# A change to a kernel

A Trainium2 kernel in raw Bass. Each change is traced through the code before it is run; then its result is given, and at the end why.

## The inputs

From the reference program:

~~~python
kernel_name = 'mk_adaln_d1_jaxref_r4_376f7b'
~~~

The reference program's inputs, by name, type and shape:

~~~text
L0_attn_x: float32 [1, 2048, 512]
L0_attn_Q_w: float32 [16, 512, 128]
L0_attn_Q_b: float32 [16, 128]
L0_attn_K_w: float32 [16, 512, 128]
L0_attn_K_b: float32 [16, 128]
L0_attn_V_w: float32 [16, 512, 128]
L0_attn_V_b: float32 [16, 128]
L0_attn_O_w: float32 [16, 128, 512]
L0_attn_O_b: float32 [512]
L0_ffn_Wr: float32 [512, 64]
L0_ffn_router_bias: float32 [64]
L0_ffn_Wg: float32 [64, 512, 128]
L0_ffn_Wu: float32 [64, 512, 128]
L0_ffn_Wd: float32 [64, 128, 512]
L0_ffn_Sg: float32 [2, 512, 512]
L0_ffn_Su: float32 [2, 512, 512]
L0_ffn_Sd: float32 [2, 512, 512]
L0_c: float32 [1, 512]
L0_wmod: float32 [512, 3072]
~~~

## The kernel

This version passes the check below. Parts that the changes do not touch are left out, as marked.

~~~python
from contextlib import ExitStack
import numpy as np
import concourse.bass as bass
from concourse import mybir
F32 = mybir.dt.float32
F32R = mybir.dt.float32r
BF16 = mybir.dt.bfloat16
F16 = mybir.dt.float16
I32 = mybir.dt.int32
U32 = mybir.dt.uint32
ALU = mybir.AluOpType
ACT = mybir.ActivationFunctionType
AX_X = mybir.AxisListType.X
P = 128
class SbufMap:
    def __init__(self, nc, at):
        self.nc, self.at = nc, at
    def place(self, name, shape, dtype):
        size = int(np.prod(shape[1:])) * (2 if dtype in (BF16, F16) else 4)
        t = self.nc.alloc_sbuf_tensor_at(name, list(shape), dtype, offset=self.at)
        self.at += (size + 31) // 32 * 32
        return t
def adaln_block(nc, x, Q_w, Q_b, K_w, K_b, V_w, V_b, O_w, O_b, Wr, router_bias, Wg, Wu, Wd, Sg, Su, Sd,
                c_in, wmod, out):
    _, S, D = x.shape
    H, _, DH = Q_w.shape
    E, _, HE = Wg.shape
    NS, _, HS = Sg.shape
    TOPK = 4
    CAP = 128
    NT = S // P
    DC = D // P
    QB = S // 512
    TB = 4
# ... lines 35 to 44 left out
    with ExitStack() as ctx:
        def sem(name):
            return ctx.enter_context(nc.semaphore(name))
        def bank(name):
            return ctx.enter_context(nc.psum_tensor(name, [P, 512], F32))
        STRIPS, GENS, PTS = 4, 3, 4
        PSCALE = 2.0 ** 14
        strip = [bank(f"strip{i}") for i in range(STRIPS)]
        gen = [bank(f"gen{i}") for i in range(GENS)]
        pv = bank("pv")
        base = (nc.sbuf_base + 63) // 64 * 64
        keep = SbufMap(nc, base)
        ident = keep.place("ident", [P, P], F32)
        causal = keep.place("causal", [P, TB * P], BF16)
        modT = keep.place("modT", [P, 6 * DC], F32)
        scale_a = keep.place("scale_a", [P, DC], F32)
        scale_b = keep.place("scale_b", [P, DC], F32)
        ga_bc = keep.place("ga_bc", [P, D], F32)
        gb_bc = keep.place("gb_bc", [P, D], F32)
        biasT = keep.place("biasT", [P, 3 * H], F32)
        bias_now = keep.place("bias_now", [P, 3], F32)
        LOGIT_UP, LOGIT_DOWN, BIAS_Q, BIAS_K, SIZE_V, BIAS_V, COLS = range(7)
        FAC_STEPS = 2
# ... lines 68 to 83 left out
        sc_col = keep.place("sc_col", [P, DC], F32)
# ... lines 85 to 90 left out
        hT_hi = a.place("hT_hi", [P, DC, S], F16)
        hT_lo = a.place("hT_lo", [P, DC, S], F16)
        w_abs = a.place("w_abs", [P, 3, DC, P], BF16)
# ... lines 94 to 96 left out
        w_sum = a.place("w_sum", [P, 3, P], BF16)
        h_rows = a.place("h_rows", [P, DC, P], BF16)
        most = a.place("most", [P, 3], F32)
        bound = a.place("bound", [P, 3], F32)
        fac = a.place("fac", [P, 3], F32)
        sizesT = a.place("sizesT", [P, 3 * H], F32)
        sizes_now = a.place("sizes_now", [P, 3], F32)
        ones_w = a.place("ones_w", [P, P], BF16)
        h_bound = a.place("h_bound", [P, DC], F32)
# ... lines 106 to 111 stand in the diff
        w_lo_t = [a.place(f"w{n}_lo", [P, DC, P], F16) for n in "qkv"]
        w_f = [a.place(f"w{n}_f", [P, DC, P], F32) for n in "qkv"]
        assert a.at == w_at + 6 * DC * P * 4
        raw = [a.place(f"w{n}_raw", [P, DC, P], F32) for n in "qkv"]
        kqv_at = a.at
        kT_hi = a.place("kT_hi", [P, S], F16)
# ... lines 118 to 123 stand in the diff
        at_f = a.place("at_f", [P, 512], F32)
        a.at += DC * P * 2
        exps_at = a.at
        exps = a.place("exps", [P, TB, S], F32)
        halves_at = a.at
        p_hi16 = a.place("p_hi16", [P, QB, TB, 512], F16)
        p_lo16 = a.place("p_lo16", [P, QB, TB, 512], F16)
        pT_at = a.at
# ... lines 132 to 146 stand in the diff
        AUS, AFS = 4, 2
        WOS = len(raw)
        assert H == QB * DC and D == 512
        wo = SbufMap(nc, hT_at).place("wo", [P, H, 2, D], F32R)
        assert hT_at + H * 2 * D * 4 <= w_at
# ... lines 152 to 171 left out
        EX = 4
# ... lines 173 to 237 left out
        r_tmp = [r.place(f"r_tmp{n}", [P, NT, TOPK], F32) for n in range(2)]
        iota_i = r.place("iota_i", [P, CAP], I32)
        iota_f = r.place("iota_f", [P, CAP], F32)
        assert r.at <= experts_end, (r.at, experts_end)
        gath = [SbufMap(nc, at).place(f"gath{i}", [P, TOPK, D], F32) for i, at in enumerate(
# ... lines 243 to 249 stand in the diff
        consts = sem("consts")
        c_step = sem("c_step")
        c_act = sem("c_act")
        mod_mm, mod_out = sem("mod_mm"), sem("mod_out")
# ... lines 254 to 258 left out
        ln_turned, ln_mod, ln_split = sem("ln_turned"), sem("ln_mod"), sem("ln_split")
        exps_clear = sem("exps_clear")
        w_step, w_split, bias_ready = sem("w_step"), sem("w_split"), sem("bias_ready")
        h_bounded, w_featured, abs_ready = sem("h_bounded"), sem("w_featured"), sem("abs_ready")
        sum_step, w_summed, w_bounds, bound_out = sem("sum_step"), sem("w_summed"), sem("w_bounds"), sem("bound_out")
        fac_step, fac_ready = sem("fac_step"), sem("fac_ready")
        cols_ready, at_scaled = sem("cols_ready"), sem("at_scaled")
        gen_done, gen_hi, gen_out = sem("gen_done"), sem("gen_hi"), sem("gen_out")
        strip_done, strip_out = sem("strip_done"), sem("strip_out")
# ... lines 268 to 308 left out
        def nth(kind, j, h):
            return h * NG + (G[kind, j] + 1)
# ... lines 311 to 338 left out
        TU = H // HH
# ... lines 340 to 348 left out
        EU = E // (len(MOE_CHUNKS) * QB)
# ... lines 350 to 358 left out
        SUMS = [strip[2], pv, gen[0], gen[1]]
# ... lines 360 to 371 left out
        def _(sp):
            def wait_alone(semaphore, value):
                sp.wait_ge(semaphore, value)
                sp.sem_inc(sp_waited, 1)
            sp.dma_start(c_col[:], c_in.rearrange("o (c p) -> p (o c)", p=P),
                         allow_slow_non_contiguous=True).then_inc(c_landed, 16)
            wm = wmod.rearrange("(c p) n -> p c n", p=P)
            xt = x.rearrange("o (t p) d -> p (o t) d", p=P)
            w_dram = [w.rearrange("h (c p) d -> h p c d", p=P) for w in (Q_w, K_w, V_w)]
            def load_x(b):
# ... lines 382 to 399 stand in the diff
                    sp.dma_start(raw[n][:], w_dram[n][bass.ds(h + 1, 1)].rearrange("o p c d -> (o p) c d")
                                 ).then_inc(raw_landed[n], 16)
            def turn_pair(h, j, r, g, part):
                rows = (p_hi16, p_lo16)[part][:, g, 2 * r:2 * r + 2, :].rearrange("p t c -> p (t c)")
                out = pT[:, slot_of(j, g), part, 2 * r:2 * r + 2].rearrange("p t k q -> p (t k) q")
                sp.dma_start_transpose(out, rows).then_inc(p_turned[slot_of(j, g)], 16)
# ... lines 406 to 424 left out
            def turn_values(h, j, ready):
                wait_alone(gen_out, nth("v", j, ready) + GENS)
# ... lines 427 to 434 left out
            def stage(h, j, prev, nxt):
                if j == 0:
                    turn_values(h, 0, h)
                turn_first_rows(h, j)
                turn_last_rows(h, j)
                if prev is not None:
                    store_at(*prev)
                if nxt is not None and nxt[1] > 1:
                    turn_values(*nxt, nxt[0])
# ... lines 444 to 579 left out
        def _(pool):
            steps = [0]
            def link(ins):
                steps[0] += 1
                ins.then_inc(pool_step, 1)
                pool.wait_ge(pool_step, steps[0])
            def wait_alone(semaphore, value):
                pool.wait_ge(semaphore, value)
                pool.sem_inc(pool_waited, 1)
# ... lines 589 to 596 left out
            nc.gpsimd.memset(ones_w[:], 1.0).then_inc(consts, 1)
            def ln_scales(base, b):
                pool.wait_ge(ln_stats, base + TB * b + TB)
                tiles = slice(TB * b, TB * b + TB)
                link(nc.gpsimd.tensor_scalar(veps[:, tiles], meanvar[:, tiles, 1], EPS, None, ALU.add))
                nc.gpsimd.tensor_tensor(rstd[:, tiles], veps[:, tiles], neghalf[:, tiles], ALU.pow
                                        ).then_inc(ln_rstd, 1)
            def ln_lo(b):
                for ch in range(DC):
                    pool.wait_ge(ln_mod, DC * b + ch + 1)
                    cols = slice(512 * b, 512 * b + 512)
                    nc.gpsimd.tensor_tensor(hT_lo[:, ch, cols], h_tmp[:, ch, :], hT_hi[:, ch, cols],
                                            ALU.subtract).then_inc(ln_split, 1)
            def by_feature(n):
                return nc.gpsimd.tensor_tensor(w_f[n][:], raw[n][:], h_bound[:].unsqueeze(2).to_broadcast([P, DC, P]),
                                               ALU.mult)
            def take_bias(h):
                for now, src in ((bias_now, biasT), (sizes_now, sizesT)):
                    rows = src[:].rearrange("p (n h) -> p n h", n=3)[:, :, bass.ds(h, 1)].rearrange("p n o -> p (n o)")
                    ins = nc.gpsimd.tensor_copy(now[:], rows)
                ins.then_inc(bias_ready, 1)
            def sizes_of_bias(out):
                return nc.gpsimd.tensor_tensor(out[:], ident[:].unsqueeze(1).to_broadcast([P, 3, P]),
                                               sizes_now[:].unsqueeze(2).to_broadcast([P, 3, P]), ALU.mult)
            def split(n, h):
# ... lines 622 to 630 stand in the diff
                for n in range(3):
                    wait_alone(raw_landed[n], h * 16 + 16)
                    by_feature(n).then_inc(w_featured, 1)
                wait_alone(fac_step, h * FAC_STEPS)
                take_bias(h)
                wait_alone(bias_ready, h + 1)
                wait_alone(w_summed, h)
# ... lines 638 to 685 stand in the diff
            split_weights(H - 1)
            for hd in range(H):
                pool.wait_ge(gen_done, nth("v", 0 if hd < H // 2 else QB - 1, H - 1))
                pool.wait_ge(wo_landed[hd % WOS], 16 * (hd // WOS + 1))
# ... lines 690 to 694 left out
            nc.gpsimd.tensor_tensor(gob[:], ga_bc[:], gob[:], ALU.mult).then_inc(gob_ready, 1)
            pool.wait_ge(gob_ready, 1)
            for i in range(NT):
                pool.wait_ge(xo_landed[i // TB], 16)
                nc.gpsimd.tensor_tensor(acc[:, i, :], acc[:, i, :], gob[:], ALU.add).then_inc(resid, 1)
# ... lines 700 to 738 left out
                        out=gath[t % GATHS][:, k, :], out_offset=None, in_=yb_dram,
                        in_offset=bass.IndirectOffsetOnAxis(ap=slot_u[:, t, k:k + 1], axis=0)
                    ).then_inc(g_landed[t % GATHS][k // 2], 16)
        @block.scalar
# ... lines 743 to 757 stand in the diff
                    act.wait_ge(w_featured, h * 3 + (n + 1))
                    ins = nc.scalar.activation(w_abs[:, n], w_f[n][:], ACT.Abs)
                ins.then_inc(abs_ready, 1)
            def gen_hi_of(kind, j, h):
                act.wait_ge(gen_done, nth(kind, j, h))
                src = bank_of(kind, j)
# ... lines 764 to 766 left out
                elif kind == "k":
                    ins = nc.scalar.activation(kT_hi[:, 512 * j:512 * j + 512], src[:], ACT.Identity,
                                               bias=cols_now[:, BIAS_K:BIAS_K + 1])
# ... lines 770 to 774 left out
            def exp_row(h, j, t):
                act.wait_ge(row_logits, h * NT + (TB * j + t + 1))
                row = exps[:, t, 0:(TB * j + t + 1) * P]
                nc.scalar.activation(row, row, ACT.Exp, bias=nbias[:, t:t + 1], scale=cols_now[:, LOGIT_UP:LOGIT_UP + 1],
                                     accum_out=rsum[:, t:t + 1]).then_inc(row_probs, 1)
            def probs_hi(h, j, prev, t):
                if t == 0 and prev is not None:
                    for g in range(min(j, prev[1]) + 1):
                        act.wait_ge(p_turned[slot_of(prev[1], g)], slot_turned(prev[1], g, prev[0]))
                act.wait_ge(rinv_ready, h * NT + (TB * j + t + 1))
                row = exps[:, t, 0:512 * (j + 1)].rearrange("p (g c) -> p g c", c=512)
                nc.scalar.activation(p_hi16[:, 0:j + 1, t, :], row, ACT.Copy, scale=rinv[:, t:t + 1]).then_inc(p_hi, 1)
# ... lines 787 to 792 left out
            def take_at_scale(h):
                act.wait_ge(cols_ready, h + 1)
                act.wait_ge(at_ready, h * QB + 1)
                nc.scalar.activation(at_scale[:], cols_now[:, SIZE_V:SIZE_V + 1], ACT.Copy, scale=1.0 / (H_TOP * PSCALE)
                                     ).then_inc(at_scaled, 1)
                nc.scalar.activation(at_bias[:], cols_now[:, BIAS_V:BIAS_V + 1], ACT.Copy).then_inc(at_scaled, 1)
            def stage(h, j, prev, nxt, ahead=None):
                exp_row(h, j, 0)
                exp_row(h, j, 1)
                if j == 0:
                    exp_row(h, j, 2)
# ... lines 804 to 811 stand in the diff
                    probs_hi(h, j, prev, 0)
                    probs_hi(h, j, prev, 1)
                    exp_row(h, j, 2)
                    exp_row(h, j, 3)
                    probs_hi(h, j, prev, 2)
# ... lines 817 to 822 left out
                elif nxt is not None:
# ... lines 824 to 827 left out
                    gen_hi_of("v", nxt[1], nxt[0])
            for n in range(3):
                act.wait_ge(raw_landed[n], 16)
                ins = nc.scalar.activation(w_abs[:, n], raw[n][:], ACT.Abs)
            ins.then_inc(abs_ready, 1)
# ... lines 833 to 846 stand in the diff
            for hh, j, prev, nxt in stages(H - 2, False):
                stage(hh, j, prev, nxt)
            for hh, j, prev, nxt in stages(H - 1, True)[0:2]:
                stage(hh, j, prev, nxt)
            def take_a(u):
# ... lines 852 to 857 left out
                nc.scalar.activation(a_hi[u % AUS][:], a_rows(u), ACT.Copy).then_inc(a_hi_ready, 1)
# ... lines 859 to 884 left out
            def ln2_mod(b, ch):
# ... lines 886 to 889 left out
                src = ln2_bank(b, ch)
# ... lines 891 to 951 left out
            for m, c in enumerate(MOE_CHUNKS):
                split_chunk_hi(c + 1)
                with act.Fori(0, QB) as b:
                    first = b * EU + m * QB * EU
# ... lines 956 to 968 left out
        def _(dve):
            steps = [0]
            def link(ins):
                steps[0] += 1
                ins.then_inc(dve_step, 1)
                dve.wait_ge(dve_step, steps[0])
# ... lines 975 to 978 left out
            nc.vector.tensor_copy(sc_bc[:], sc_col[:].unsqueeze(2).to_broadcast([P, DC, P])).then_inc(c_step, 1)
# ... lines 980 to 989 left out
            def ln_normalise(base, b, rows, dst):
                dve.wait_ge(ln_rstd, base // TB + b + 1)
                dve.wait_ge(ln_stats, base + TB * b + TB)
                for t in range(TB):
# ... lines 994 to 1013 stand in the diff
                if kind == "q":
                    ins = nc.vector.scalar_tensor_tensor(qT_lo[:], src[:], cols_now[:, BIAS_Q:BIAS_Q + 1], qT_hi[:], ALU.add,
                                                         ALU.subtract)
                elif kind == "k":
                    cols = slice(512 * j, 512 * j + 512)
                    ins = nc.vector.scalar_tensor_tensor(kT_lo[:, cols], src[:], cols_now[:, BIAS_K:BIAS_K + 1], kT_hi[:, cols],
                                                         ALU.add, ALU.subtract)
                else:
                    ins = nc.vector.tensor_tensor(vT16[:, 1, :], src[:], vT16[:, 0, :], ALU.subtract)
                ins.then_inc(gen_out, 1)
            def wait_alone(semaphore, value):
                dve.wait_ge(semaphore, value)
                dve.sem_inc(dve_waited, 1)
            def take_bounds(h, src):
                wait_alone(w_bounds, h + 1)
                nc.vector.tensor_reduce(most[:], src, AX_X, ALU.max).then_inc(bound_out, 1)
            def factors(h):
                wait_alone(bound_out, h + 1)
                nc.vector.tensor_scalar(bound[:], most[:], 1.0 / W_TOP, 1e-15, ALU.mult, ALU.add).then_inc(fac_step, 1)
                wait_alone(bias_ready, h + 1)
                nc.vector.tensor_copy(cols_next[:, BIAS_V:BIAS_V + 1], bias_now[:, 2:3])
                wait_alone(fac_step, h * FAC_STEPS + 1)
                wait_alone(w_split, h * 3)
                nc.vector.reciprocal(fac[:], bound[:]).then_inc(fac_ready, 1)
# ... lines 1038 to 1048 left out
            def score_row(h, j, t):
# ... lines 1050 to 1067 left out
            def row_inverse(h, j, t):
                n = h * NT + (TB * j + t + 1)
                dve.wait_ge(row_probs, n)
                nc.vector.tensor_scalar(rsum_small[:, t:t + 1], rsum[:, t:t + 1], 1.0 / PSCALE, None, ALU.mult
                                        ).then_inc(rsum_scaled, 1)
                dve.wait_ge(rsum_scaled, n)
                nc.vector.reciprocal(rinv[:, t:t + 1], rsum_small[:, t:t + 1]).then_inc(rinv_ready, 1)
            def probs_lo(h, j, t):
                dve.wait_ge(p_hi, h * NT + (TB * j + t + 1))
                row = exps[:, t, 0:512 * (j + 1)].rearrange("p (g c) -> p g c", c=512)
                nc.vector.scalar_tensor_tensor(p_lo16[:, 0:j + 1, t, :], row, rinv[:, t:t + 1], p_hi16[:, 0:j + 1, t, :],
                                               ALU.mult, ALU.subtract).then_inc(p_lo, 1)
            def stage(h, j, nxt, ahead=True):
# ... lines 1081 to 1103 left out
                        take_columns(h + 1)
                probs_lo(h, j, 2)
                probs_lo(h, j, 3)
                if nxt is not None:
                    hn, jn = nxt
# ... lines 1109 to 1118 stand in the diff
                    if jn in (0, 2):
                        gen_out_of("v", jn, hn)
            def ln_stat_of(b):
                dve.wait_ge(x_landed[b], 16)
                ln_stat(0, b, x_sb)
            bounds = strip[STRIPS - 1][:, 0:3 * P].rearrange("p (n d) -> p n d", n=3)
# ... lines 1125 to 1179 stand in the diff
            for hh, j, prev, nxt in stages(H - 2, False):
                stage(hh, j, nxt, ahead=False)
            for hh, j, prev, nxt in stages(H - 1, True)[0:2]:
                stage(hh, j, nxt)
            def ln2_lo(b, ch):
                dve.wait_ge(ln_mod, NT + DC * b + ch + 1)
                cols = slice(512 * b, 512 * b + 512)
                nc.vector.tensor_tensor(h2T_lo[:, ch, cols], h2_tmp[:], h2T_hi[:, ch, cols].bitcast(F32),
                                        ALU.subtract).then_inc(ln_split, 1)
# ... lines 1189 to 1194 left out
            def ln2_rows(b):
                if b >= 1:
                    dve.wait_ge(n2_stored, 16 * b)
                    dve.wait_ge(ln_turned, NT + DC * b)
# ... lines 1199 to 1395 left out
            for m, c in enumerate(MOE_CHUNKS):
                scale_chunk(c + 1)
                split_chunk_lo(c + 1)
                with dve.Fori(0, QB) as b:
                    first = b * EU + m * QB * EU
# ... lines 1401 to 1416 left out
            def combine_beside(step):
# ... lines 1418 to 1420 left out
                for t in COMBINE[step]:
# ... lines 1422 to 1426 left out
                    dve.sem_inc(combined, 1)
                    dve.sem_inc(gath_free, 1)
# ... lines 1429 to 1431 left out
            shared_units(UNIT_AFTER, OUT_AFTER, AFTER, GATE_UP_AFTER, {}, combine_beside)
        @block.tensor
        def _(pe):
            def matmul3(o, a_hi, a_lo, b_hi, b_lo, start, stop):
# ... lines 1436 to 1454 stand in the diff
                n = "qkv".index(kind)
                pe.wait_ge(gen_out, nth(kind, j, h))
                o = bank_of(kind, j)
                if kind == "q":
                    pe.wait_ge(ln_split, DC * (j + 1))
                if j == 0:
                    pe.wait_ge(w_split, h * 3 + (n + 1))
                for ch in range(DC):
                    cols = slice(512 * j, 512 * j + 512)
# ... lines 1464 to 1472 stand in the diff
                for n, (t, ch, w) in enumerate(score_units(j)):
                    u = strips_before(j) + n
                    if j == 1 and n == STRIPS - 1 and bounds:
                        pe.wait_ge(bound_out, h + 2)
                    pe.wait_ge(strip_out, h * NSTRIP + (u + 1))
                    o = strip[u % STRIPS]
                    rows, cols = slice(P * t, P * t + P), slice(512 * ch, 512 * ch + w)
                    last = matmul3(o[:, 0:w], qT_hi[:, rows], qT_lo[:, rows], kT_hi[:, cols], kT_lo[:, cols],
                                   True, True)
                    last.then_inc(strip_done, 1)
            def sum_values(h, j):
                pe.wait_ge(at_ready, h * QB + (j + 1))
                pe.wait_ge(v_turned, h * (16 * QB) + 16 * (j + 1))
                for g in range(j + 1):
                    slot = slot_of(j, g)
                    pe.wait_ge(p_turned[slot], slot_turned(j, g, h))
                    for kt in range(TB):
                        t0 = kt if g == j else 0
                        out = pv[:, P * t0:512].rearrange("p (t q) -> p t q", q=P)
                        last = matmul3(out, v16[:, g, 0, kt, :], v16[:, g, 1, kt, :], pT[:, slot, 0, t0:TB, kt, :],
                                       pT[:, slot, 1, t0:TB, kt, :], g == 0 and kt == 0, g == j and kt == TB - 1)
                    last.then_inc(pv_group, 1)
            def ln2_turn(b, ch):
# ... lines 1496 to 1498 left out
                if b == QB - 1 and ch >= 2:
                    pe.wait_ge(ln_mod, n - 1)
                for t in range(TB):
                    last = nc.tensor.transpose(ln2_bank(b, ch)[:, P * t:P * t + P], n2[:, 0, t, P * ch:P * ch + P],
                                               ident[:])
                last.then_inc(ln_turned, 1)
            def next_bounds(h):
                pe.wait_ge(strip_out, h * NSTRIP + (STRIPS + strips_before(1)))
                weight_bounds(h + 1, strip[STRIPS - 1])
            def stage(h, j, prev, nxt, bounds=True, ahead=True):
# ... lines 1509 to 1515 left out
                    sum_values(*prev)
                if nxt is not None:
                    hn, jn = nxt
                    if j > 0:
# ... lines 1520 to 1535 stand in the diff
                nc.tensor.matmul(gen[2][:, 0:3 * P].rearrange("p (n d) -> p n d", n=3), h_rows[:, ch, :],
                                 w_abs[:, :, ch, :], start=ch == 0, stop=False)
# ... lines 1538 to 1563 stand in the diff
            for hh, j, prev, nxt in stages(H - 2, False):
                stage(hh, j, prev, nxt, ahead=False)
            for hh, j, prev, nxt in stages(H - 1, True):
                stage(hh, j, prev, nxt, bounds=False)
            pe.wait_ge(gen_out, NG * H + GENS)
            for i in range(NT):
                if i == 2:
                    sum_values(H - 1, QB - 1)
                if i >= GENS:
                    pe.wait_ge(o_out, i - GENS + 1)
                for hd in range(H):
# ... lines 1575 to 1579 left out
                    last = matmul3(gen[i % GENS][:], a_hi[u % AUS][:, hd % HH, :], a_lo[u % AUS][:, hd % HH, :],
                                   wo_part(0, hd), wo_part(1, hd), hd == 0, hd == H - 1)
                    if hd % HH == HH - 1:
                        last.then_inc(a_used, 1)
                b = i // TB
                if i % TB == 0 and b >= 1:
                    if b == 1:
                        pe.wait_ge(strip_out, NSTRIP * H + STRIPS)
# ... lines 1588 to 1592 left out
            def logits(b):
# ... lines 1594 to 1599 left out
                for ch in range(DC):
                    last = matmul3(r_logitsT[b][0:E, :], wr_hi[:, ch, :], wr_lo[:, ch, :],
                                   h2T_hi[:, ch, cols], h2T_lo[:, ch, cols], ch == 0, ch == DC - 1)
                last.then_inc(logitsT_mm, 1)
            def turn_logits(b):
                pe.wait_ge(logitsT_out, QB if b >= 2 else b + 1)
                for t in range(TB):
                    at = E * (TB * (b % 2) + t)
# ... lines 1608 to 1750 left out
def kernel(**inputs):
# ... lines 1752 to 1755 left out
    for name in _INS:
        arr = np.ascontiguousarray(inputs[name])
        arrays[f"in_{name}"] = arr
        args.append(nc.dram_tensor(f"in_{name}", arr.shape, mybir.dt.from_np(arr.dtype), kind="ExternalInput").ap())
    shape = inputs["L0_attn_x"].shape
    args.append(nc.dram_tensor("out_y", shape, F32, kind="ExternalOutput").ap())
# ... lines 1762 to 1764 left out
~~~

## The check

Each version is built for the chip and then run in the instruction-level simulator with its race detector on. The run must end, and the outputs must be finite and agree with the reference within bounds. A version can fail by a data race, a semaphore race, a deadlock, NaN or inf, wrong values, a read of memory that it has not written, or a refusal by the build. The simulator fills memory that was never written with NaN and refuses most reads of bytes that still belong to an earlier tile.

## Change 1, to the kernel above

~~~diff
--- before.py
+++ after.py
@@ -106,6 +106,10 @@
         h_part = a.place("h_part", [P, DC], F32)
         mod_scale = a.place("mod_scale", [P, DC], F32)
         mod_shift = a.place("mod_shift", [P, DC], F32)
+        sc_bc = a.place("sc_bc", [P, DC, P], F32)
+        bias_rows = a.place("bias_rows", [3 * H, P], F32)
+        h_tmp = a.place("h_tmp", [P, DC, 512], F32)
+        n1 = [a.place("n1_0", [P, TB, D], F32)]
         assert a.at <= hT_at + 2 * DC * S * 4
         a.at = w_at = hT_at + 2 * DC * S * 4
         w_hi_t = [a.place(f"w{n}_hi", [P, DC, P], F16) for n in "qkv"]
@@ -118,6 +122,8 @@
         kT_lo = a.place("kT_lo", [P, S], F16)
         qT_hi = a.place("qT_hi", [P, 512], F16)
         qT_lo = a.place("qT_lo", [P, 512], F16)
+        n1.append(a.place("n1_1", [P, TB, D], F32))
+        assert a.at <= kqv_at + 2 * (S + 512) * 4
         a.at = v16_at = kqv_at + 2 * (S + 512) * 4
         v16 = a.place("v16", [P, QB, 2, TB, P], F16)
         vT16 = a.place("vT16", [P, 2, 512], F16)
@@ -132,15 +138,9 @@
         pT = a.place("pT", [P, PTS, 2, TB, TB, P], F16)
         spare_at = a.at
         assert a.at <= nc.sbuf_usable_end, a.at
-        pre = SbufMap(nc, exps_at)
-        n1 = pre.place("n1", [P, 2, TB, D], F32)
-        h_tmp = pre.place("h_tmp", [P, DC, 512], F32)
-        assert pre.at <= halves_at, pre.at
         pre = SbufMap(nc, halves_at)
-        wmod_sb = pre.place("wmod_sb", [P, DC, 3 * D], F32)
-        sc_bc = pre.place("sc_bc", [P, DC, P], F32)
-        mod_tmp = pre.place("mod_tmp", [P, 2, D], F32)
-        bias_rows = pre.place("bias_rows", [3 * H, P], F32)
+        wmod_a = pre.place("wmod_a", [P, DC, 2 * D], F32)
+        wmod_b = pre.place("wmod_b", [P, DC, 2 * D], F32)
         assert pre.at <= pT_at, pre.at
         x_sb = SbufMap(nc, pT_at).place("x_sb", [P, NT, D], F32)
         HH = TB
@@ -243,7 +243,7 @@
             (yb_at, xb_at, routed_experts_at, routed_experts_at + TOPK * D * 4))]
         assert EX >= TOPK and 3 * EX >= 2 * TOPK and len(gath) == GATHS
         c_landed = sem("c_landed")
-        mod_landed = [sem(f"mod_landed_{n}") for n in ("sa_ca", "ga", "sb_cb", "gb")]
+        mod_landed = [sem(f"mod_landed_{n}") for n in ("sa_ca", "sb_cb", "ga", "gb")]
         x_landed = [sem(f"x_landed{b}") for b in range(QB)]
         rows_landed, ob_landed = sem("rows_landed"), sem("ob_landed")
         raw_landed = [sem(f"raw_landed_{n}") for n in "qkv"]
@@ -382,18 +382,19 @@
                 sp.dma_start(x_sb[:, TB * b:TB * b + TB, :], xt[:, TB * b:TB * b + TB, :]).then_inc(x_landed[b], 16)
             for n, bias in enumerate((Q_b, K_b, V_b)):
                 sp.dma_start(bias_rows[H * n:H * n + H, :], bias).then_inc(rows_landed, 16)
-            sp.dma_start(wmod_sb[:, :, 0:2 * D], wm[:, :, 0:2 * D]).then_inc(mod_landed[0], 16)
+            sp.dma_start(wmod_a[:], wm[:, :, 0:2 * D]).then_inc(mod_landed[0], 16)
             load_x(0)
-            load_x(1)
             for n in range(3):
                 sp.dma_start(raw[n][:], w_dram[n][0]).then_inc(raw_landed[n], 16)
+            load_x(1)
+            sp.dma_start(wmod_b[:], wm[:, :, 3 * D:5 * D]).then_inc(mod_landed[1], 16)
             load_x(2)
             load_x(3)
-            sp.dma_start(wmod_sb[:, :, 2 * D:3 * D], wm[:, :, 2 * D:3 * D]).then_inc(mod_landed[1], 16)
             sp.wait_ge(mod_mm, 3)
-            sp.dma_start(wmod_sb[:, :, 0:2 * D], wm[:, :, 3 * D:5 * D]).then_inc(mod_landed[2], 16)
-            sp.wait_ge(mod_mm, 4)
-            sp.dma_start(wmod_sb[:, :, 2 * D:3 * D], wm[:, :, 5 * D:6 * D]).then_inc(mod_landed[3], 16)
+            for n, part in ((2, 2), (3, 5)):
+                sp.dma_start(wmod_a[:, :, (n - 2) * D:(n - 1) * D], wm[:, :, part * D:part * D + D]
+                             ).then_inc(mod_landed[n], 16)
+            sp.wait_ge(abs_ready, 1)
             def load_weights(h):
                 for n in range(3):
                     sp.wait_ge(w_featured, h * 3 + (n + 1))
@@ -622,9 +623,9 @@
                 wait_alone(fac_ready, h + 1)
                 nc.gpsimd.tensor_tensor(w_f[n][:], w_f[n][:], fac[:, n:n + 1].unsqueeze(2).to_broadcast([P, DC, P]), ALU.mult
                                         ).then_inc(w_step, 1)
-                wait_alone(w_step, h * 6 + (2 * n + 1))
+                wait_alone(w_step, h * 6 + (2 * n - 2))
                 nc.gpsimd.tensor_copy(w_hi_t[n][:], w_f[n][:]).then_inc(w_step, 1)
-                wait_alone(w_step, h * 6 + (2 * n + 2))
+                wait_alone(w_step, h * 6 + (2 * n - 1))
                 nc.gpsimd.tensor_tensor(w_lo_t[n][:], w_f[n][:], w_hi_t[n][:], ALU.subtract).then_inc(w_split, 1)
             def prepare(h):
                 wait_alone(w_split, h * 3)
@@ -638,48 +639,57 @@
                 sizes_of_bias(b_diag).then_inc(sum_step, 1)
                 wait_alone(abs_ready, h + 1)
                 nc.gpsimd.tensor_tensor(w_pair[:], w_abs[:, :, 0:2, :], w_abs[:, :, 2:4, :], ALU.add).then_inc(sum_step, 1)
-                wait_alone(sum_step, h * 3 - 1)
+                wait_alone(sum_step, h * 3 - 4)
                 nc.gpsimd.tensor_tensor(w_one[:], w_pair[:, :, 0, :], w_pair[:, :, 1, :], ALU.add).then_inc(sum_step, 1)
-                wait_alone(sum_step, h * 3)
+                wait_alone(sum_step, h * 3 - 3)
                 wait_alone(w_bounds, h)
                 nc.gpsimd.tensor_tensor(w_sum[:], w_one[:], b_diag[:], ALU.add).then_inc(w_summed, 1)
             def split_weights(h):
                 wait_alone(gen_done, nth("v", QB - 1, h - 1))
                 for n in range(3):
                     split(n, h)
+            def clear_above(t):
+                rows = exps[:, t, :].rearrange("p (j c) -> p j c", j=QB)[:, :, (t + 1) * P:]
+                nc.gpsimd.memset(rows, 0.0).then_inc(exps_clear, 1)
+            for t in range(TB - 1):
+                clear_above(t)
             pool.wait_ge(consts, 4)
             ln_scales(0, 0)
             pool.wait_ge(mod_out, 1)
             take_bias(0)
             pool.wait_ge(bias_ready, 1)
             sizes_of_bias(w_sum).then_inc(w_summed, 1)
-            ln_scales(0, 1)
             pool.wait_ge(h_bounded, 1)
-            def first_weights(n):
+            for n in range(3):
                 pool.wait_ge(raw_landed[n], 16)
                 by_feature(n).then_inc(w_featured, 1)
-                pool.wait_ge(w_featured, n + 1)
-            first_weights(0)
-            split(0, 0)
             ln_lo(0)
-            first_weights(1)
-            split(1, 0)
-            first_weights(2)
+            ln_scales(0, 1)
             ln_scales(0, 2)
+            ln_lo(1)
+            pool.wait_ge(w_split, 3)
+            for n in range(3):
+                pool.wait_ge(raw_landed[n], 32)
+                by_feature(n).then_inc(w_featured, 1)
+            pool.wait_ge(fac_step, FAC_STEPS)
+            take_bias(1)
+            pool.wait_ge(bias_ready, 2)
+            pool.wait_ge(w_bounds, 1)
+            sizes_of_bias(w_sum).then_inc(w_summed, 1)
             ln_scales(0, 3)
-            ln_lo(1)
-            split(2, 0)
             ln_lo(2)
-            def clear_above(t):
-                rows = exps[:, t, :].rearrange("p (j c) -> p j c", j=QB)[:, :, (t + 1) * P:]
-                nc.gpsimd.memset(rows, 0.0).then_inc(exps_clear, 1)
-            pool.wait_ge(ln_turned, NT)
-            clear_above(0)
-            clear_above(1)
             ln_lo(3)
+            def gate(rows):
+                sign, size = h_tmp[:, 0, :], h_tmp[:, 1, :]
+                link(nc.gpsimd.tensor_scalar(sign, rows, 0.0, 2.0, ALU.is_ge, ALU.mult))
+                link(nc.gpsimd.tensor_scalar(sign, sign, -1.0, None, ALU.add))
+                link(nc.gpsimd.tensor_tensor(size, sign, rows, ALU.mult))
+                link(nc.gpsimd.tensor_scalar(size, size, 0.25, None, ALU.max))
+                link(nc.gpsimd.tensor_tensor(rows, sign, size, ALU.mult))
             pool.wait_ge(ln_split, NT)
-            clear_above(2)
-            prepare(1)
+            pool.wait_ge(mod_out, 5)
+            gate(ga_bc[:])
+            gate(gb_bc[:])
             with pool.Fori(0, H - 2) as h:
                 split_weights(h + 1)
                 prepare(h + 2)
@@ -743,15 +753,21 @@
         def _(act):
             act.wait_ge(c_landed, 16)
             nc.scalar.activation(c_exp[:], c_col[:], ACT.Exp, scale=-1.0).then_inc(c_act, 1)
-            def ln_modulate(b):
-                for ch in range(DC):
-                    act.wait_ge(ln_turned, DC * b + ch + 1)
-                    if b >= 1:
-                        act.wait_ge(ln_split, DC * (b - 1) + ch + 1)
-                    nc.scalar.activation(hT_hi[:, ch, 512 * b:512 * b + 512], strip[ch][:], ACT.Identity,
-                                         bias=mod_shift[:, ch:ch + 1], scale=mod_scale[:, ch:ch + 1])
-                    nc.scalar.activation(h_tmp[:, ch, :], strip[ch][:], ACT.Identity,
-                                         bias=mod_shift[:, ch:ch + 1], scale=mod_scale[:, ch:ch + 1]).then_inc(ln_mod, 1)
+            def ln_modulate(b, ch):
+                act.wait_ge(ln_turned, DC * b + ch + 1)
+                if b >= 1:
+                    act.wait_ge(ln_split, DC * (b - 1) + ch + 1)
+                nc.scalar.activation(hT_hi[:, ch, 512 * b:512 * b + 512], strip[ch][:], ACT.Identity,
+                                     bias=mod_shift[:, ch:ch + 1], scale=mod_scale[:, ch:ch + 1])
+                nc.scalar.activation(h_tmp[:, ch, :], strip[ch][:], ACT.Identity,
+                                     bias=mod_shift[:, ch:ch + 1], scale=mod_scale[:, ch:ch + 1]).then_inc(ln_mod, 1)
+            def first_hi(n):
+                act.wait_ge(w_featured, n + 1)
+                act.wait_ge(fac_ready, 1)
+                nc.scalar.activation(w_hi_t[n][:], w_f[n][:], ACT.Copy, scale=fac[:, n:n + 1]).then_inc(w_step, 1)
+            def take_gate(n):
+                act.wait_ge(mod_mm, 6 + n)
+                nc.scalar.activation((ga_bc, gb_bc)[n][:], (pv, gen[2])[n][:], ACT.Copy).then_inc(mod_out, 1)
             def weight_sizes(h):
                 act.wait_ge(w_summed, h)
                 for n in range(3):
@@ -804,8 +820,6 @@
                     exp_row(h, j, 3)
                     gen_hi_of("q", nxt[1], nxt[0])
                     gen_hi_of("k", nxt[1], nxt[0])
-                    if prev is None:
-                        weight_sizes(ahead)
                     for t in range(TB):
                         probs_hi(h, j, prev, t)
                 else:
@@ -833,14 +847,33 @@
             act.sem_inc(at_ready, 1)
             act.sem_inc(at_stored, 16)
             act.wait_ge(mod_out, 2)
-            ln_modulate(0)
-            ln_modulate(1)
+            for ch in range(DC):
+                ln_modulate(0, ch)
+                if ch < 3:
+                    first_hi(ch)
             gen_hi_of("q", 0, 0)
-            ln_modulate(2)
+            ln_modulate(1, 0)
+            ln_modulate(1, 1)
             gen_hi_of("k", 0, 0)
-            ln_modulate(3)
+            ln_modulate(1, 2)
+            ln_modulate(1, 3)
             gen_hi_of("v", 0, 0)
-            stage(0, 0, None, (0, 1), 1)
+            for t in range(TB):
+                exp_row(0, 0, t)
+            take_gate(0)
+            take_gate(1)
+            for ch in range(DC):
+                ln_modulate(2, ch)
+            gen_hi_of("q", 1, 0)
+            gen_hi_of("k", 1, 0)
+            act.wait_ge(w_bounds, 1)
+            weight_sizes(1)
+            for ch in range(DC):
+                ln_modulate(3, ch)
+            for t in range(TB):
+                probs_hi(0, 0, None, t)
+            take_at_scale(0)
+            gen_hi_of("v", 1, 0)
             with act.Fori(0, H - 2) as h:
                 for hh, j, prev, nxt in stages(h, False):
                     stage(hh, j, prev, nxt, h + 2)
@@ -994,20 +1027,6 @@
                     i = TB * b + t
                     nc.vector.tensor_scalar(dst[:, t, :], rows[:, i, :], meanvar[:, i, 0:1], rstd[:, i:i + 1],
                                             ALU.subtract, ALU.mult).then_inc(ln_norm, 1)
-            def columns(first, src):
-                tmp = mod_tmp[:, 0, :].rearrange("p (c d) -> p c d", c=DC)
-                link(nc.vector.tensor_tensor(tmp, src[:].rearrange("p (c d) -> p c d", c=DC),
-                                             ident[:].unsqueeze(1).to_broadcast([P, DC, P]), ALU.mult))
-                link(nc.vector.tensor_reduce(modT[:, first:first + DC], tmp, AX_X, ALU.add))
-            def scale_of(first, dst):
-                link(nc.vector.tensor_scalar(dst[:], modT[:, first:first + DC], 1.0, None, ALU.add))
-                dve.sem_inc(mod_out, 1)
-            def gate(src, dst):
-                link(nc.vector.tensor_scalar(mod_tmp[:, 0, :], src, 0.0, 2.0, ALU.is_ge, ALU.mult))
-                link(nc.vector.scalar_tensor_tensor(mod_tmp[:, 1, :], mod_tmp[:, 0, :], -1.0, src, ALU.add, ALU.mult))
-                link(nc.vector.tensor_scalar(mod_tmp[:, 1, :], mod_tmp[:, 1, :], 0.25, None, ALU.max))
-                link(nc.vector.scalar_tensor_tensor(dst[:], mod_tmp[:, 0, :], -1.0, mod_tmp[:, 1, :], ALU.add,
-                                                    ALU.mult))
             def gen_out_of(kind, j, h):
                 src = bank_of(kind, j)
                 dve.wait_ge(gen_hi, nth(kind, j, h))
@@ -1109,10 +1128,6 @@
                     if j > 0:
                         gen_out_of("q", jn, hn)
                         gen_out_of("k", jn, hn)
-                    if isinstance(h, int) and h == 0 and j == 0:
-                        dve.wait_ge(mod_mm, 7)
-                        gate(pv[:], gb_bc)
-                        dve.sem_inc(mod_out, 1)
                     if j == 0 and ahead:
                         take_bounds(h + 1, bounds)
                         factors(h + 1)
@@ -1125,55 +1140,66 @@
             def normalise_x(b):
                 if b >= 2:
                     dve.wait_ge(ln_turned, DC * (b - 2) + DC)
-                ln_normalise(0, b, x_sb, n1[:, b % 2])
+                ln_normalise(0, b, x_sb, n1[b % 2])
             dve.wait_ge(mod_mm, 1)
             link(nc.vector.tensor_copy(biasT[:], pv[:, 0:3 * H]))
             nc.vector.scalar_tensor_tensor(sizesT[:], biasT[:], -1.0, biasT[:], ALU.mult, ALU.max).then_inc(mod_out, 1)
             ln_stat_of(0)
-            ln_stat_of(1)
-            normalise_x(0)
-            dve.wait_ge(mod_mm, 2)
-            columns(0, gen[0])
             dve.wait_ge(mod_mm, 3)
-            columns(DC, gen[1])
+            link(nc.vector.tensor_copy(modT[:, 0:2 * DC], gen[0][:, 0:2 * DC]))
             link(nc.vector.tensor_scalar(scale_a[:], modT[:, DC:2 * DC], 1.0, None, ALU.add))
             link(nc.vector.scalar_tensor_tensor(h_most[:], scale_a[:], -1.0, scale_a[:], ALU.mult, ALU.max))
             link(nc.vector.scalar_tensor_tensor(shift_most[:], modT[:, 0:DC], -1.0, modT[:, 0:DC], ALU.mult, ALU.max))
             link(nc.vector.scalar_tensor_tensor(h_bound[:], h_most[:], float(D) ** 0.5, shift_most[:], ALU.mult, ALU.add))
             link(nc.vector.tensor_scalar(h_bound[:], h_bound[:], 1e-30, None, ALU.max))
+            nc.vector.tensor_copy(h_rows[:], h_bound[:].unsqueeze(2).to_broadcast([P, DC, P])).then_inc(h_bounded, 1)
+            normalise_x(0)
             link(nc.vector.reciprocal(h_part[:], h_bound[:]))
             nc.vector.scalar_tensor_tensor(mod_scale[:], h_part[:], H_TOP, scale_a[:], ALU.mult, ALU.mult)
             link(nc.vector.scalar_tensor_tensor(mod_shift[:], h_part[:], H_TOP, modT[:, 0:DC], ALU.mult, ALU.mult))
             dve.sem_inc(mod_out, 1)
-            nc.vector.tensor_copy(h_rows[:], h_bound[:].unsqueeze(2).to_broadcast([P, DC, P])).then_inc(h_bounded, 1)
             dve.sem_inc(gen_out, GENS)
             dve.sem_inc(at_scaled, 2)
             take_bounds(0, gen[2][:, 0:3 * P].rearrange("p (n d) -> p n d", n=3))
-            normalise_x(1)
             factors(0)
             take_columns(0)
+            ln_stat_of(1)
+            def first_lo(n):
+                dve.wait_ge(w_step, n + 1)
+                nc.vector.scalar_tensor_tensor(w_lo_t[n][:], w_f[n][:], fac[:, n:n + 1], w_hi_t[n][:], ALU.mult,
+                                               ALU.subtract).then_inc(w_split, 1)
+            first_lo(0)
+            first_lo(1)
+            first_lo(2)
+            dve.wait_ge(mod_mm, 5)
+            link(nc.vector.tensor_copy(modT[:, 3 * DC:5 * DC], gen[1][:, 0:2 * DC]))
+            link(nc.vector.tensor_scalar(scale_b[:], modT[:, 4 * DC:5 * DC], 1.0, None, ALU.add))
+            dve.sem_inc(mod_out, 1)
+            normalise_x(1)
+            gen_out_of("q", 0, 0)
             ln_stat_of(2)
-            ln_stat_of(3)
+            gen_out_of("k", 0, 0)
             normalise_x(2)
-            gen_out_of("q", 0, 0)
-            normalise_x(3)
-            dve.wait_ge(mod_mm, 4)
-            gate(pv[:], ga_bc)
-            dve.sem_inc(mod_out, 1)
-            dve.wait_ge(mod_mm, 5)
-            columns(3 * DC, gen[2])
-            dve.sem_inc(mod_out, 1)
-            dve.wait_ge(mod_mm, 6)
-            columns(4 * DC, pv)
-            scale_of(4 * DC, scale_b)
-            gen_out_of("k", 0, 0)
             gen_out_of("v", 0, 0)
-            dve.wait_ge(mod_out, 5)
-            dve.wait_ge(ln_split, NT)
             dve.wait_ge(exps_clear, TB - 1)
             dve.sem_inc(strip_out, STRIPS)
             dve.sem_inc(pv_group, GROUPS)
-            stage(0, 0, (0, 1))
+            score_row(0, 0, 0)
+            score_row(0, 0, 1)
+            row_inverse(0, 0, 0)
+            score_row(0, 0, 2)
+            row_inverse(0, 0, 1)
+            score_row(0, 0, 3)
+            row_inverse(0, 0, 2)
+            row_inverse(0, 0, 3)
+            ln_stat_of(3)
+            gen_out_of("q", 1, 0)
+            normalise_x(3)
+            gen_out_of("k", 1, 0)
+            for t in range(TB):
+                probs_lo(0, 0, t)
+            take_bounds(1, pv[:, 0:3 * P].rearrange("p (n d) -> p n d", n=3))
+            factors(1)
             with dve.Fori(0, H - 2) as h:
                 for hh, j, prev, nxt in stages(h, False):
                     stage(hh, j, nxt)
@@ -1436,19 +1462,26 @@
                 nc.tensor.matmul(o, a_hi, b_hi, start=start, stop=False)
                 nc.tensor.matmul(o, a_hi, b_lo, start=False, stop=False)
                 return nc.tensor.matmul(o, a_lo, b_hi, start=False, stop=stop)
-            def mod_rows(o, part):
+            def mod_rows(o, rows):
                 for ch in range(DC):
-                    last = nc.tensor.matmul(o[:], sc_bc[:, ch, :], wmod_sb[:, ch, part * D:part * D + D],
-                                            start=ch == 0, stop=ch == DC - 1)
+                    last = nc.tensor.matmul(o[:], sc_bc[:, ch, :], rows[:, ch, :], start=ch == 0, stop=ch == DC - 1)
+                last.then_inc(mod_mm, 1)
+            def mod_columns(o, rows):
+                for m in range(DC):
+                    for ch in range(DC):
+                        last = nc.tensor.matmul(o[:, m:m + 1], rows[:, ch, P * m:P * m + P], sc_col[:, ch:ch + 1],
+                                                start=ch == 0, stop=ch == DC - 1)
                 last.then_inc(mod_mm, 1)
             def ln_turn(b):
                 for ch in range(DC):
                     if b >= 1:
                         pe.wait_ge(ln_mod, DC * (b - 1) + ch + 1)
+                    if b == 2:
+                        pe.wait_ge(strip_out, STRIPS + ch + 1)
                     for t in range(TB):
                         if ch == 0:
                             pe.wait_ge(ln_norm, TB * b + t + 1)
-                        last = nc.tensor.transpose(strip[ch][:, P * t:P * t + P], n1[:, b % 2, t, P * ch:P * ch + P],
+                        last = nc.tensor.transpose(strip[ch][:, P * t:P * t + P], n1[b % 2][:, t, P * ch:P * ch + P],
                                                    ident[:])
                     last.then_inc(ln_turned, 1)
             def project(kind, j, h):
@@ -1464,9 +1497,9 @@
                     last = matmul3(o[:], w_hi_t[n][:, ch, :], w_lo_t[n][:, ch, :],
                                    hT_hi[:, ch, cols], hT_lo[:, ch, cols], ch == 0, ch == DC - 1)
                 last.then_inc(gen_done, 1)
-            def weight_bounds(h, o):
+            def weight_bounds(h, o, start=True):
                 pe.wait_ge(w_summed, h + 1)
-                nc.tensor.matmul(o[:, 0:3 * P], ones_w[:], w_sum[:].rearrange("p n d -> p (n d)"), start=True, stop=True
+                nc.tensor.matmul(o[:, 0:3 * P], ones_w[:], w_sum[:].rearrange("p n d -> p (n d)"), start=start, stop=True
                                  ).then_inc(w_bounds, 1)
             def score(h, j, bounds=True):
                 pe.wait_ge(gen_out, nth("k", j, h) + GENS)
@@ -1520,16 +1553,13 @@
                         project("q", jn, hn)
                         project("k", jn, hn)
                     project("v", jn, hn)
-                if prev is None:
-                    next_bounds(h)
             pe.wait_ge(consts, 4)
             pe.wait_ge(rows_landed, 48)
             nc.tensor.transpose(pv[:, 0:3 * H], bias_rows[:], ident[0:3 * H, 0:3 * H]).then_inc(mod_mm, 1)
             pe.wait_ge(c_step, 1)
             pe.wait_ge(mod_landed[0], 16)
-            mod_rows(gen[0], 0)
-            mod_rows(gen[1], 1)
-            ln_turn(0)
+            mod_columns(gen[0][:, 0:DC], wmod_a[:, :, 0:D])
+            mod_columns(gen[0][:, DC:2 * DC], wmod_a[:, :, D:2 * D])
             pe.wait_ge(h_bounded, 1)
             pe.wait_ge(abs_ready, 1)
             for ch in range(DC):
@@ -1538,26 +1568,36 @@
             pe.wait_ge(w_summed, 1)
             nc.tensor.matmul(gen[2][:, 0:3 * P], ones_w[:], w_sum[:].rearrange("p n d -> p (n d)"), start=False,
                              stop=True).then_inc(w_bounds, 1)
+            ln_turn(0)
             pe.wait_ge(mod_landed[1], 16)
+            mod_columns(gen[1][:, 0:DC], wmod_b[:, :, 0:D])
+            mod_columns(gen[1][:, DC:2 * DC], wmod_b[:, :, D:2 * D])
+            project("q", 0, 0)
+            ln_turn(1)
+            pe.wait_ge(mod_out, 3)
+            project("k", 0, 0)
+            project("v", 0, 0)
+            pe.wait_ge(ln_mod, 2 * DC)
+            score(0, 0)
+            pe.wait_ge(mod_landed[2], 16)
             pe.wait_ge(mod_out, 1)
-            mod_rows(pv, 2)
-            ln_turn(1)
-            project("q", 0, 0)
+            mod_rows(pv, wmod_a[:, :, 0:D])
+            project("q", 1, 0)
+            pe.wait_ge(mod_landed[3], 16)
+            pe.wait_ge(gen_out, nth("v", 0, 0) + GENS)
+            mod_rows(gen[2], wmod_a[:, :, D:2 * D])
+            project("k", 1, 0)
             ln_turn(2)
-            project("k", 0, 0)
-            pe.wait_ge(mod_landed[2], 16)
-            pe.wait_ge(bound_out, 1)
-            mod_rows(gen[2], 0)
+            pe.wait_ge(mod_out, 5)
+            project("v", 1, 0)
             ln_turn(3)
-            pe.wait_ge(mod_out, 3)
-            mod_rows(pv, 1)
-            pe.wait_ge(mod_out, 4)
-            project("v", 0, 0)
-            pe.wait_ge(mod_landed[3], 16)
-            pe.wait_ge(mod_out, 5)
-            mod_rows(pv, 2)
-            stage(0, 0, None, (0, 1))
-            pe.wait_ge(mod_out, 6)
+            pe.wait_ge(abs_ready, 2)
+            for ch in range(DC):
+                nc.tensor.matmul(pv[:, 0:3 * P].rearrange("p (n d) -> p n d", n=3), ones_w[:], w_abs[:, :, ch, :],
+                                 start=ch == 0, stop=False)
+            weight_bounds(1, pv, False)
+            pe.wait_ge(ln_mod, QB * DC)
+            pe.wait_ge(bound_out, 2)
             with pe.Fori(0, H - 2) as h:
                 for hh, j, prev, nxt in stages(h, False):
                     stage(hh, j, prev, nxt)
~~~

### Trace

1. The hunks, in order.
- Placement: `sc_bc`, `bias_rows`, `h_tmp` and `n1_0` go behind hT, `n1_1` goes behind qT_lo, and `wmod_a`/`wmod_b` lie over p_hi16/p_lo16. `mod_tmp` is gone.
- SP: new load order. `mod_landed` is now sa_ca, sb_cb, ga, gb, and there is a wait on `abs_ready`.
- Pool: `w_step` and `sum_step` constants, exps cleared at the start, head 1 prepared by hand, gates on Pool.
- ACT: `ln_modulate(b, ch)`, `first_hi`, `take_gate`, and stage (0,0) unrolled.
- DVE: column copies, `first_lo`, stage (0,0) unrolled.
- PE: `mod_columns`, a `strip_out` wait in `ln_turn(2)`, head-1 bounds into pv, new order.

2. Space. The four loads of x and `b` up to 3 imply QB=4, so S=2048, H=16 and DC=4.
- Added behind hT: 2048+512+8192+8192 = 18944 bytes in a 32768-byte tail. The printed neighbours there (w_abs 3072, h_rows 1024, w_sum 768 and small ones) leave room.
- kqv: kT 8192 + qT 2048 = 10240, plus n1_1 8192 = 18432, under 20480. n1_1 shares no byte with kT or qT.
- wmod_a and wmod_b are 16384 each. p_hi16 and p_lo16 are 16384 each, so the fit is exact.

3. Do the overlays hold?
- p_hi16 is written by `probs_hi(0,0)` on ACT after `take_gate(1)`, which waits `mod_mm` 7, the last read of wmod_a.
- p_lo16 is written by DVE after its wait on `mod_mm` 5, the last read of wmod_b.
- wmod_a is reloaded after `sp.wait_ge(mod_mm, 3)`: bias transpose 1, two `mod_columns` 2 and 3.
- x_sb lies over pT. The first turn needs p_hi. `probs_hi` follows `ln_modulate(3, ch)`, whose `ln_turned` follows `ln_norm` 16, the last x_sb read. Closed.
- exps no longer shares bytes with n1 or h_tmp, so `clear_above` at the start meets nothing, and DVE waits `exps_clear` 3 before the first score row.

4. `w_step`. Head 0 now gives 3 (ACT), and each later head gives 6. Before head h the count is 6h-3. After the multiply of n it is 6h-3+2n+1 = 6h+2n-2, and after the copy 6h+2n-1. Both constants match; for h=1, n=0 the values are 4 and 5. ACT's three increments are ordered before Pool's because Pool waits `w_split` 3, which DVE raises only after `w_step` 3.

5. `sum_step`. `prepare` now starts at h=2, three increments each. After two the count is 3(h-2)+2 = 3h-4, and after three 3h-3. It matches.

6. `mod_out`. DVE gives 1 (sizesT), 2 (mod_shift), 3 (scale_b). ACT gives 4 and 5. Can ACT's increments meet a wait for 3? `take_gate(0)` needs `mod_mm` 6, and PE issues that matmul after `pe.wait_ge(mod_out, 3)`. Ordered. No printed wait asks for 6.

7. Column matmuls. `o[:, m:m+1]` gets rows[K, 128] as stationary and `sc_col` as moving, so out[p] is element P*m+p of the part: the layout modT needs. Each column opens with start. The Trainium skill's PSUM page says `first_mm` clears bits over the bank, not data, and each earlier column is already complete, so none is lost. `sc_col` precedes the `sc_bc` copy behind `c_step`. DVE copies gen[0] after `mod_mm` 3 and gen[1] after 5; parts 0,1 and 3,4 land in modT 0:2DC and 3DC:5DC.

8. Banks.
- gen[2]: head-0 bounds are read before `bound_out`, then fac, then `w_split`, before any project. `mod_rows(gen[2])` waits for `gen_out` of v(0,0). v(1,0) waits `mod_out` 5, after ACT's read.
- gen[1]: k(0,0) follows `mod_out` 3, after the modT copy.
- pv: bias read by `mod_out` 1, gate read by `mod_out` 5, head-1 bounds read by `bound_out` 2, which PE awaits before the loop.
- strips: `score(0, 0)` follows `ln_mod` 8. `ln_turn(2)` waits `strip_out` 5..8, with credit 4 and one row per strip. The loop follows `ln_mod` 16. No two engines meet in a bank.

9. Head-1 bounds. pv accumulates ones × |w_f| over four chunks, starting at ch 0, then `weight_bounds(1, pv, False)` adds the bias diagonal on the same 384 columns. No start falls between. The feature factor is already in w_f, so `ones_w` replaces `h_rows`. Correct sum.

10. Is w_abs overwritten too soon? `weight_sizes(1)` is preceded by `act.wait_ge(w_bounds, 1)`. For `weight_sizes(2)` the wait `w_summed` 2 no longer shows that w_abs was read, since PE is now the reader. But its `w_featured` 7 comes from `prepare(2)`, after Pool's `split_weights(1)`, which waits `gen_done` of v(3,0), issued on PE after the bounds matmuls. The skill's tensor page states matmuls complete in program order. Closed by that chain.

11. w_f, fac and raw. Pool's second `by_feature` waits `w_split` 3, after both ACT and DVE have read w_f. `factors(1)` rewrites fac after `w_split` 3. The in-place split of head 1 waits `fac_ready` 2, behind `w_bounds` 2 and `abs_ready` 2, so ACT's Abs has read w_f. Raw is reloaded after `abs_ready` 1 and `w_featured`. `take_bias(1)` follows `fac_step` 2, and w_sum is rewritten after `w_bounds` 1.

12. A cycle? First part:
- DVE `normalise_x(0)` needs only `ln_rstd` 1. `take_bounds(0)` needs PE's bounds, which PE issues before `ln_turn(0)`.
- ACT `first_hi` needs `fac_ready` 1, which waits on no LN modulation.
- Pool `ln_lo(0)` gets `ln_mod` 4, then `ln_scales(0,1)` gets `ln_stats` 8.
- Pool `ln_scales(0,2)` needs `ln_stat_of(2)`, after `gen_out` q(0,0). That needs `ln_split` 4, already given, and ACT's `gen_hi`.

13. Middle and last parts.
- q(1,0) needs `ln_split` 8 from `ln_lo(1)`, which Pool runs before its wait on raw 32.
- `take_gate(1)` needs `mod_mm` 7: PE needs v(0,0) out, which DVE does before the scores.
- `normalise_x(3)` needs `ln_rstd` 4, and Pool reaches it after `ln_stats` 16, raw 32 and `fac_step` 2.
- `ln_modulate(3)` needs `ln_split` 9..12 from `ln_lo(2)`, fed by `ln_modulate(2)` earlier on ACT.
- DVE `probs_lo` waits for `probs_hi`; then `w_bounds` 2 needs only `abs_ready` 2 and `w_summed` 2.
SP's call of `load_weights(0)` is left out; its needs, `w_featured` 1..3, come early.

14. Gates. Pool waits `ln_split` 16 and `mod_out` 5, so h_tmp is free and ga_bc/gb_bc are written. The steps give sign, |rows|, a floor of 0.25, then sign × size, with a `link` between dependents; this is the removed formula. The operands are SBUF only, legal for Pool. Later readers come behind Pool's weight splits.

15. qT reuse. ACT's q(1,0) overwrites qT_hi after `exp_row(0, 0, 3)`, hence after all four scores. DVE writes qT_lo after `score_row(0, 0, 3)`. `n1[0]` is rewritten after `ln_turned` 4, `n1[1]` after 8, and h_tmp after `ln_split` of the previous block.

16. Weighing. No count, overlay or bank fails on the printed lines. The riskiest new access is the w_abs rewrite for head 2, closed by `wait_alone(gen_done, nth("v", QB - 1, h - 1))`. Omitted code remains the residual risk. The forecast is a pass.

Verdict before the run: it passes the check (chance of passing: 80 in 100).

### Result

The version passed the check. It also gave the right result on a Trainium2 chip.

## Why change 1 passed

A near version failed with a data race:

~~~text
PsumBankConflict: PSUM bank conflict (core 0): DVE READ(gen2) and the earlier PE WRITE(gen2) both use PSUM bank 6, partitions 0-31, and nothing orders them: the earlier instruction is PE instruction #57 and engine DVE is only synchronized with PE instructions through #38.
Prior Instruction I-5442 :  PE Matmult out=[dt.float32@gen2_set+384:[[512, 128], [1, 1]]] in=[dt.float32@sc_col_74_set+2:[[4, 128], [1, 1]], dt.float32@wmod_b_126_set+2048:[[4096, 128], [1, 128]]] start_tensor_calc=False stop_tensor_calc=False tile_size=(128, 128) tile_position=(0, 0) 
[cut]
~~~

From that version to this one:

~~~diff
--- before.py
+++ after.py
@@ -1173,5 +1173,5 @@
             first_lo(2)
             dve.wait_ge(mod_mm, 5)
-            link(nc.vector.tensor_copy(modT[:, 3 * DC:5 * DC], gen[2][:, 3 * P:3 * P + 2 * DC]))
+            link(nc.vector.tensor_copy(modT[:, 3 * DC:5 * DC], gen[1][:, 0:2 * DC]))
             link(nc.vector.tensor_scalar(scale_b[:], modT[:, 4 * DC:5 * DC], 1.0, None, ALU.add))
             dve.sem_inc(mod_out, 1)
@@ -1571,10 +1571,10 @@
             ln_turn(0)
             pe.wait_ge(mod_landed[1], 16)
-            mod_columns(gen[2][:, 3 * P:3 * P + DC], wmod_b[:, :, 0:D])
-            mod_columns(gen[2][:, 3 * P + DC:3 * P + 2 * DC], wmod_b[:, :, D:2 * D])
+            mod_columns(gen[1][:, 0:DC], wmod_b[:, :, 0:D])
+            mod_columns(gen[1][:, DC:2 * DC], wmod_b[:, :, D:2 * D])
             project("q", 0, 0)
             ln_turn(1)
+            pe.wait_ge(mod_out, 3)
             project("k", 0, 0)
-            pe.wait_ge(mod_out, 3)
             project("v", 0, 0)
             pe.wait_ge(ln_mod, 2 * DC)
~~~

The weakest place is the bank that receives the sb/cb columns while DVE reads the head-0 bounds from gen[2]. PE does not wait for that read: after the bounds matmul come `ln_turn(0)` and `pe.wait_ge(mod_landed[1], 16)`, then the column matmuls.

Here they go to gen[1]: `mod_columns(gen[1][:, 0:DC], wmod_b[:, :, 0:D])`. DVE copies gen[1] after `mod_mm` 5, and `pe.wait_ge(mod_out, 3)` holds k(0,0) until that copy is done.

The near version wrote `gen[2][:, 3 * P:3 * P + DC]`. Its message names PE #57 writing gen2 at element 384, which is 3·128, from wmod_b, while DVE is synchronized with PE only through #38. The cut message does not show the DVE instruction. It is `take_bounds(0)`, which waits only for `w_bounds` 1: in PE's printed order the bias transpose, 32 column matmuls, four bounds matmuls and the `w_bounds` matmul make 38, and 16 transposes and three column matmuls more make 57, while the later modT copy waits for `mod_mm` 5. Columns 0–383 and 384 do not overlap, but the rule, given by the Trainium skill's PSUM page and applied by the message, is bank × quadrant. On a chip such a collision is an error; no chip run of the near version is shown.

Moving `mod_out` 3 ahead of k(0,0) follows from the new bank. `bank_of` is not printed, so the gen[1] mapping of k is inferred.

The trace in hindsight. Step 8 decided it: it puts the gen[2] read before later writers and k(0,0) behind `mod_out` 3, though step 16 ranked w_abs as riskiest. Two statements are too narrow. Step 12: "needs only `ln_rstd` 1"; `ln_normalise` also waits `ln_stats` 4, raised earlier by DVE's own statistics. Step 13: "needs only `abs_ready` 2 and `w_summed` 2"; on PE that matmul also stands behind `pe.wait_ge(mod_out, 5)` and `ln_turn(3)`. Neither makes a cycle. Step 8 rests on the unprinted `bank_of` and on the unprinted strip counts, step 13 on the unprinted `load_weights(0)` call. The pass settles those doubts for the simulator, and the chip run gave the right result.

To carry over. When a change moves a matmul output into free columns of a PSUM bank, check that no other engine is still reading any column of that bank and quadrant, and move the wait for the bank's next writer along with it.
